# A change to a kernel

A Trainium2 kernel in raw Bass. Each change is traced through the code before it is run; then its result is given, and at the end why.

## The inputs

The reference program's inputs, by name, type and shape:

~~~text
x: float32 [4, 512, 256]
ctx_1024: float32 [4, 512, 256]
fside_BxSxS2_0: float32 [4, 512, 512]
mask_BxSxS2_ik1: int32 [4, 512, 512]
L0_attn_a_param: float32 [256]
L0_attn_w_in: float32 [8, 32, 32]
L0_attn_w_a: float32 [8, 32, 32]
L0_xattn_in_proj_w: float32 [768, 256]
L0_xattn_in_proj_b: float32 [768]
L0_xattn_out_w: float32 [256, 256]
L0_xattn_out_b: float32 [256]
L0_ffn_W_fc: float32 [1024, 256]
L0_ffn_b_fc: float32 [1024]
L0_ffn_A_fc: float32 [16, 256]
L0_ffn_B_fc: float32 [1024, 16]
L0_ffn_W_proj: float32 [256, 1024]
L0_ffn_b_proj: float32 [256]
L0_ffn_A_proj: float32 [16, 1024]
L0_ffn_B_proj: float32 [256, 16]
L1_attn_in_proj_weight: float32 [768, 256]
L1_attn_in_proj_bias: float32 [768]
L1_attn_out_proj_weight: float32 [256, 256]
L1_attn_out_proj_bias: float32 [256]
L1_xattn_wq_k: float32 [256, 256]
L1_xattn_wq_b: float32 [256]
L1_xattn_wk_k: float32 [256, 256]
L1_xattn_wk_b: float32 [256]
L1_xattn_wv_k: float32 [256, 256]
L1_xattn_wv_b: float32 [256]
L1_xattn_wo_k: float32 [256, 256]
L1_xattn_wo_b: float32 [256]
L1_ffn_g1: float32 [256]
L1_ffn_Wq: float32 [256, 256]
L1_ffn_Wdkv: float32 [256, 128]
L1_ffn_Wuk: float32 [128, 256]
L1_ffn_Wuv: float32 [128, 256]
L1_ffn_Wo: float32 [256, 256]
L1_ffn_g2: float32 [256]
L1_ffn_gate_w: float32 [256, 8]
L1_ffn_w1: float32 [8, 256, 512]
L1_ffn_w2: float32 [8, 512, 256]
~~~

## The kernel

This version passes the check below. Parts that the changes do not touch are left out, as marked.

~~~python
import concourse.bass as bass
from concourse import mybir
from contextlib import ExitStack
F32 = mybir.dt.float32
BF16 = mybir.dt.bfloat16
F16 = mybir.dt.float16
I32 = mybir.dt.int32
U32 = mybir.dt.uint32
ALU = mybir.AluOpType
ACT = mybir.ActivationFunctionType
AX = mybir.AxisListType
P = 128
NB, S, D = 4, 512, 256
H, HD = 16, 16
NT = S // P
NC = D // P
G, J = 4, 4
F = 1024
NF = F // P
R = 16
LAT = 128
NE, EH = 8, 512
# ... lines 23 to 29 left out
NEG = -998244352.0
LOWEST = -3.0e38
RMAX = bass.bass_isa.ReduceOp.max
Q_PARTS = (0, 0, 1, 1, 0, 2)
K_PARTS = (0, 1, 0, 1, 2, 0)
ROWS = len(Q_PARTS) * HD
Q_SLOPE = ROWS
K_SLOPE = ROWS + 3
ALL_ROWS = ROWS + 9
CLAMPED = {h: (0 if h < 7 else 1 if h < 9 else 2, 2 if h % 2 == 0 else 1) for h in range(11)}
# ... lines 40 to 45 left out
CLAMP_COLS = _at
# ... lines 47 to 59 left out
FFN_AT = PACK_AT["fc"][0]
GATES_END = PACK_AT["l0_qb"][0]
QKV = 3 * NC * D
QKVO = QKV + NC * D
CONST = {"ident": 0, "tri_q": P, "tri_k": 2 * P, "clamp_ident": 3 * P}
CONST_COLS = 4 * P
BATCHES = ((0, 1), (2, 3))
TILES = [(2 * S * len(batch) - NE) // P + NE for batch in BATCHES]
WEIGHT_SLOTS = 3
KEPT_FROM = 10
PACKED = 8
GATHERS = 4
# ... lines 72 to 80 left out
WINDOW, ALIBI, MASKED, CAUSAL = range(4)
UNITS = 4 * NB
QUADS = {WINDOW: 1, ALIBI: NT, MASKED: NT, CAUSAL: NT}
S_BANKS = (0, 1)
T_BANKS = (2, 3, 4)
V_BANK = 5
SIDE_BANKS = (6, 7)
LATE_BANKS = S_BANKS + T_BANKS + (V_BANK,)
PROBS = 3
GROUPED = 2
MAXIMA = 4
def kind_of(u):
    return u // NB
def quads(u):
# ... lines 95 to 100 stand in the diff
FAMILY = {"RS": "LS", "RZ": "LZ", "FS": "LS", "FZ": "LZ"}
FINAL = [[(0, 1, 2, 3)]] * (NB - 1) + [[(0, 1, 2), (3,)]]
NORM_AFTER = {WINDOW: 1, ALIBI: 3, MASKED: 4}
def batch_of(b):
# ... lines 105 to 121 stand in the diff
            ffn += [("LS", b, 2), ("LZ", b, 2)]
        if a == CAUSAL:
# ... lines 124 to 132 stand in the diff
        else:
            later += [("RS", b, 6), ("RZ", b, 6), ("HT", b, 0), ("HT", b, 1), ("RO", b), ("RA", b), ("RK", b)]
            if b == 0:
                loads += [("RC",)]
# ... lines 137 to 164 left out
        for g in range(G):
            score += [("S", u, g, s, n) for s in range(quads(u)) for n in range(J)] + [("P", u, g)]
            turned += [("M", u, g)]
            for s in range(quads(u)):
                keys += [("T", u, g, s, n) for n in range(J)]
                if a == MASKED:
                    grouped += [("E", u, g, s, 0), ("E", u, g, s, 1)]
                values += [("V", u, g, s)]
            values += [("C", u, g)]
# ... lines 174 to 180 stand in the diff
              "QK": "DVE", "VP": "DVE", "OU": "DVE", "DN": "DVE", "RO": "DVE", "EU": "DVE"}
def side_items(st):
    if st[0] == "ZT":
        return [st, st]
    return [st] if st[0] in SIDE_KINDS and not (st[0] == "DN" and st[3] > 0) else []
def late(st):
    return st[0] in ("EH", "EU", "ED") and tile_at(*st[1:]) >= KEPT_FROM
# ... lines 188 to 195 left out
def parts_of(st, rings):
    kind, rest = st[0], st[1:]
    side = []
    ring, banks = (rings["late"], LATE_BANKS) if late(st) else (rings["side"], SIDE_BANKS)
    for i in range(len(side_items(st))):
        if len(ring) + i >= len(banks):
            old = ring[i - len(banks)]
            if old[0] == "DN":
# ... lines 204 to 213 stand in the diff
        return [("DVE", 5.5, [(("QS",), "DVE"), (("LP", 1, 3), "ACT")])]
    if kind in ("WL", "WO"):
        a, = rest
# ... lines 217 to 244 stand in the diff
               4: (("OU", 2 * NB + b, 1), "DVE")}[n]
        return [("DVE", 2.5, [src]), ("POOL", 1.0, [])]
    if kind == "RS":
        b, n = rest
        src = (("LZ", b, 4), "DVE") if n == 5 else (("OU", 3 * NB + b, 1), "DVE")
# ... lines 250 to 253 left out
    if kind == "RZ":
        b, n = rest
        more = [(("TR", 3 * NB + b - 1, 1, 1), "PE") if b else (("UP", NB - 1, NF - 1), "PE")] if n == 5 else []
        return [("DVE", 2.0, [(("RS", b, n), "POOL")] + more)]
    if kind == "TR":
        u, f, c = rest
        a, b = kind_of(u), seq_of(u)
        src = {(0, 1): ("LZ", b, 0), (1, 0): ("LZ", b, 1), (1, 1): ("LZ", b, 2), (2, 1): ("LZ", b, 3), (3, 1): ("RZ", b, 5)}[a, f]
# ... lines 262 to 265 left out
    if kind == "XB":
        u, f = rest
        return [("POOL", 2.2, [(("TR", u, f, 1), "PE")])]
    if kind == "UP":
        b, m = rest
        more = [(("DN", b - 1, 1, 3), "PE")] if b else [(("QZ", 1, 1), "DVE")]
# ... lines 272 to 278 stand in the diff
        out = [("PE", 2 * mm, side + [(("GE", b, j // 2), "ACT")] + more)]
        return out + ([("DVE", 0.65, [(("XB", NB + b, 0), "POOL")])] if j == 3 else [])
    if kind == "LT":
        u, = rest
        return [("PE", 2 * mm, side + [(("TR", u, 1, 1), "ACT")]), ("ACT", 0.6, [(("VP", u - 1, 1), "PE")])]
    if kind == "QK":
# ... lines 285 to 307 stand in the diff
        b, i = rest
        room = {0: [(("DN", NB - 1, 1, 3), "PE")], 1: [(("T", 2 * NB - 1, G - 1, NT - 1, J - 1), "PE")]}
        more = ([(("MN", b, i - 1), "ACT")] if i else
                room.get(b, [(("V", 2 * NB + b - 2, G - 1, NT - 1), "PE"), (("S", 2 * NB + b - 2, G - 1, NT - 1, J - 1), "DVE")]))
        return [("SP", 0.5, more, 3.5)]
    if kind == "MN":
        b, i = rest
        return [("ACT", 1.95, [(("ML", b, i), "SP")])]
    if kind == "S":
        u, g, s, n = rest
# ... lines 318 to 324 stand in the diff
        if a == CAUSAL:
            pe = 0.055 * (s + 2)
        dve = 0.6 if a in (WINDOW, ALIBI) else 0.67 if a == MASKED else 0.07 + 0.133 * (s + 1)
# ... lines 328 to 335 left out
    if kind == "M":
        u, g = rest
        ring = rings["t"]
        room = [(ring[-len(T_BANKS)], "ACT")] if len(ring) >= len(T_BANKS) else []
# ... lines 340 to 342 left out
    if kind == "T":
# ... lines 344 to 346 left out
        room = [(ring[-len(T_BANKS)], "ACT")] if len(ring) >= len(T_BANKS) else []
        more = [(("M", u, g), "SP")]
# ... lines 349 to 357 left out
        slot = []
        if n == 0 and len(rings["q"]) >= PROBS:
            slot = [(("V",) + rings["q"][-PROBS], "PE")]
        if (u, g, s, n) == (0, 0, 0, 0):
            slot = [(("LP", 1, 3), "PE")]
        return [("PE", pe, room + more), ("ACT", act, slot)]
    if kind == "E":
        u, g, s, h = rest
        q = NT * g + s
        more = [(("ML", seq_of(u), 2), "SP")]
# ... lines 368 to 370 left out
    if kind == "V":
        u, g, s = rest
        a = kind_of(u)
        more = [(("T", u, g, s, J - 1), "ACT"), (("VP", u, 1), "DVE")]
# ... lines 375 to 380 left out
    if kind == "C":
        u, g = rest
        i = G * u + g - 2
        more = [(("C", i // G, i % G), "SP"), (("R", i // G, i % G), "DVE")] if i >= 0 else []
# ... lines 385 to 390 left out
    if kind == "N":
        u, c = rest
        return [("DVE", 1.5, [(("R", u, 2 * c + 1), "SP"), (("C", u, 2 * c + 1), "SP")])]
    if kind == "OU":
        u, v = rest
# ... lines 396 to 402 stand in the diff
        return [("PE", 0.6, side + [(("RZ", b, 6), "DVE")]), ("ACT", 0.6, [(("RO", b - 1), "PE")] if b else [])]
    if kind == "RO":
# ... lines 405 to 416 stand in the diff
        k, = rest
        return [("PE", 0.3, side + [(("RK", b), "DVE") for b in BATCHES[k]] + [(("RC",), "SP")]), ("DVE", 6.0, [])]
    if kind == "SX":
        b, t = rest
        return [("POOL", 2.54, [(("RB", batch_of(b)), "DVE")], 1.3)]
    if kind == "EA":
        last = (UNITS - 1, G - 1, NT - 1, J - 1)
        return [("SP", 0.8, [(("T",) + last, "PE"), (("S",) + last, "PE")], 1.6)]
    if kind in ("EW", "EX", "EH", "EU", "ED"):
        k, i = rest[:2]
        at = tile_at(k, i)
        if kind == "EW":
            room = [(tile_steps(("EU", "ED")[rest[2]], at - WEIGHT_SLOTS), "PE")] if at >= WEIGHT_SLOTS else []
            return [("SP", 1.0, [(("RB", k), "DVE"), (("V", 3 * NB - 1, G - 1, NT - 1), "PE")] + room, 1.6)]
        if kind == "EX":
            room = [(tile_steps("EH", at - 2), "PE")] if at > 1 else []
            return [("SP", 0.5, [(("SX", BATCHES[k][-1], NT - 1), "POOL")] + room, 0.6)]
        last = [(("S", UNITS - 1, G - 1, NT - 1, J - 1), "DVE"), (("C", UNITS - 1, G - 1), "ACT")] if late(st) else []
        if kind == "EH":
            return [("PE", 0.3, side + last + [(("EX", k, i), "SP")]), ("ACT", 0.4, [(tile_steps("EU", at - 2), "PE")] if at > 1 else [])]
# ... lines 437 to 440 left out
        more = 0.0 if at < KEPT_FROM else 0.8 if at == KEPT_FROM or i % PACKED == 0 else 0.2
# ... lines 442 to 483 left out
    if st[0] in ATTENTION:
        return LAG.get(st[0], 0.0) + LAG.get((st[0], kind_of(st[1])), 0.0)
    if st[0] in EXPERTS:
# ... lines 487 to 490 left out
    heads = [0] * len(strands)
# ... lines 492 to 508 left out
        st = strands[i][heads[i]]
# ... lines 510 to 525 left out
        if st[0] in ("M", "T"):
# ... lines 527 to 535 left out
    for i, st in enumerate(order):
        if st[0] == "S":
            rings["s"].append((i, st))
        elif st[0] in ("M", "T"):
# ... lines 540 to 550 left out
    for i, before, begin, end in pe_runs:
# ... lines 552 to 595 left out
QUAD_AT = {st: i for i, st in enumerate(QUAD_ITEMS)}
NORMS = [st for st in ORDER if st[0] in ("LS", "RS")]
def nth(*st):
    return COUNT[st]
def norm_before(st):
    mine = [x for x in NORMS[:NORMS.index(st)] if norm_buffer(x[2]) == norm_buffer(st[2])]
# ... lines 602 to 608 left out
def decoder(nc, ins, out):
    ctx = ExitStack()
    with ctx:
        def sb(name, shape, dt=F32):
            return ctx.enter_context(nc.sbuf_tensor(name, shape, dt))
        def sem(name):
            return ctx.enter_context(nc.semaphore(name))
        pack = sb("pack", [P, FFN_AT])
        const = sb("const", [P, CONST_COLS], BF16)
# ... lines 618 to 621 left out
        ct = sb("ct", [P, NC, S])
        of_expert = sb("of_expert", [P, H * S])
        qs, ks = (of_expert[:, i * H * S // 2:(i + 1) * H * S // 2].bitcast(BF16).rearrange("p (h s) -> p h s", h=H) for i in range(2))
# ... lines 625 to 627 left out
        rest = sb("rest", [P, NC, S])
        parts = sb("parts", [P, 2, 3, NC, S], BF16)
# ... lines 630 to 633 left out
        sums = [sb(f"sums{i}", [P, J * S // P]) for i in range(2)]
        wa = sb("wa", [P, QKVO])
# ... lines 636 to 647 left out
        half = sb("half", [P, NT])
# ... lines 649 to 660 left out
        def side_bank(*st, i=0):
            if late(st):
                return bank(LATE_BANKS[LATE_AT[st] % len(LATE_BANKS)])
            return bank(SIDE_BANKS[(SIDE_AT[st] + i) % len(SIDE_BANKS)])
# ... lines 665 to 676 left out
        clamp = room_b[:, 0:CLAMP_COLS // 2].bitcast(F16)
# ... lines 678 to 688 left out
        slots = [room_a[:, 0:2048], room_a[:, 2048:4096], room_b[:, 0:2048]]
        w1 = [slot[:, 0:NC * EH].rearrange("p (c n) -> p c n", c=NC) for slot in slots]
# ... lines 691 to 705 left out
        lora = prob[0:R, :, :, :].rearrange("p i j s -> p (i j s)")[:, 0:2 * (D + F)]
# ... lines 707 to 722 left out
        s_ffnw = sem("ffn_weights_loaded")
        s_lora = sem("lora_loaded")
        s_const = [sem(f"constants_{i}_loaded") for i in range(4)]
        s_in = [sem(f"input_{b}_loaded") for b in range(NB)]
# ... lines 727 to 734 stand in the diff
        s_kept = sem("all_experts_loaded")
        s_consts = sem("routing_constants_loaded")
        s_zf = sem("places_zeroed")
        s_sx = [sem(f"batch_{k}_sorted") for k in range(len(BATCHES))]
        s_ex = [sem(f"sorted_tokens_{i}_loaded") for i in range(2)]
# ... lines 740 to 772 left out
        s_tr = sem("turned")
# ... lines 774 to 784 left out
        s_f = sem("rest_ready")
        s_p1 = sem("second_part_ready")
        s_p2 = sem("third_part_ready")
# ... lines 788 to 795 left out
        s_t = sem("key_major_ready")
# ... lines 797 to 821 left out
        s_edc = sem("expert_down_copied")
        s_ea = sem("expert_added")
        def side_freed(st):
            freed = {"LP": s_lpc, "GT": s_gate, "ZT": s_zc, "TR": s_xt, "LT": s_lat, "UP": s_hid, "HT": s_htc, "QK": s_f,
# ... lines 826 to 839 stand in the diff
            sp.dma_start(const[:, :], ins["const"]).then_inc(s_const[0], 16)
# ... lines 841 to 847 stand in the diff
                sp.dma_start(xg[b], ins["x"][b]).then_inc(s_in[b], 16)
            for st in ORDER:
                kind = st[0]
                if kind == "WL":
                    a = st[1]
                    sp.wait_ge(s_vp, nth("VP", NB * a - 1, 1))
                    sp.dma_start(wa[:, 0:QKV], ins["attention"][a][:, 0:QKV]).then_inc(s_wa, 16)
                elif kind == "WO":
                    a = st[1]
                    sp.wait_ge(s_ou, nth("OU", NB * a - 1, 1))
                    sp.dma_start(wa[:, QKV:QKVO], ins["attention"][a][:, QKV:QKVO]).then_inc(s_wo, 16)
                elif kind == "CL":
                    u = st[1]
                    sp.wait_ge(s_vp, nth("VP", u - 1, 1))
# ... lines 862 to 880 stand in the diff
                        sp.wait_ge(s_mn, nth("MN", b, i - 1))
                    elif b == 0:
                        sp.wait_ge(s_dn, DOWN[NB - 1, 1])
                    elif b == 1:
                        sp.wait_ge(s_s, nth("S", 2 * NB - 1, G - 1, NT - 1, J - 1))
                        sp.wait_ge(s_t, nth("T", 2 * NB - 1, G - 1, NT - 1, J - 1))
# ... lines 887 to 889 left out
                    dst, src = masks(b)[2], ("mask", "mask_t", "group")[i]
                    sp.dma_start(dst if i == 2 else dst.bitcast(I32), ins[src][b]).then_inc(s_ml[b % 2][i], 16)
                elif kind == "M":
# ... lines 893 to 895 left out
                    sp.dma_start(qs[at:at + 3, J * g:J * g + J, :], mrow[g % 2][:, :]).then_inc(s_md[g % 2], 16)
                elif kind == "C":
# ... lines 898 to 900 left out
                    sp.dma_start(sums[i][:, :], oraw[i][HD:P:32, :]).then_inc(s_spread[i], 16)
                    if u:
                        sp.wait_ge(s_ou, nth("OU", u - 1, 1))
                    for n in range(J):
                        at = 64 * i + HD * n
                        sp.dma_start(otc[at:at + HD, g // 2, :], oraw[i][32 * n:32 * n + HD, :]).then_inc(s_packed[i], 16)
                elif kind == "R":
# ... lines 908 to 910 left out
                    before = 2 * u + g // 2 - 1
                    if before >= 0:
                        sp.wait_ge(s_o, nth("N", before // 2, before % 2))
                    sp.dma_start(rs[64 * i:64 * i + 64:HD, :], sums[i][:, :]).then_inc(s_rows[i], 16)
                elif kind == "ZF":
                    k = st[1]
                    sp.wait_ge(s_zero, 1)
                    sp.dma_start(xs[k].rearrange("(i p) n -> p i n", p=P), y2[:, 0:1, :].to_broadcast([P, TILES[k], D])).then_inc(s_zf, 16)
                elif kind == "RC":
                    sp.wait_ge(s_hid, nth("UP", NB - 1, NF - 1))
# ... lines 921 to 925 left out
                elif kind == "EW":
                    k, i, j = st[1:]
                    at = tile_at(k, i)
                    slot = at % WEIGHT_SLOTS
# ... lines 930 to 964 left out
        def _(pe):
# ... lines 966 to 975 left out
            for st in ORDER:
# ... lines 977 to 1062 left out
                elif kind == "LT":
                    u = st[1]
                    pe.wait_ge(s_xt, nth("TR", u, 1, 1))
                    sum_of(side_bank(*st), [(w3("m_lat", NC)[:, n, :], xt[:, n, :]) for n in range(NC)]).then_inc(s_lt, 1)
                elif kind == "QK":
# ... lines 1068 to 1072 left out
                    src, n_in = xt, NC
                    if o and a in (WINDOW, MASKED):
                        pe.wait_ge(s_ct, 16 * (nth("CL", u) + 1 if u else 1))
                        src = ct
                    if o and a == CAUSAL:
                        pe.wait_ge(s_lat, nth("LT", u))
                        src, n_in = lat, 1
                    sum_of(side_bank(*st), [(weight(o)[:, n, c * P:(c + 1) * P], src[:, n, :]) for n in range(n_in)]).then_inc(s_qk, 1)
                elif kind == "VP":
                    u, v = st[1:]
                    a = kind_of(u)
                    src, n_in = {WINDOW: (ct, NC), ALIBI: (xt, NC), MASKED: (ct, NC), CAUSAL: (lat, 1)}[a]
# ... lines 1085 to 1095 left out
                elif kind == "S":
                    u, g, s, n = st[1:]
                    a, h, at = kind_of(u), J * g + n, S_AT[st]
                    dst = score_bank(*st)
                    if at == 0:
# ... lines 1101 to 1107 stand in the diff
                    if a == WINDOW:
                        for q in range(NT):
                            t = slice(q * P, (q + 1) * P)
                            i = pe.matmul(dst[:, t], qs[0:rows, h, t], ks[0:rows, h, t], start=True, stop=True)
                    elif a == CAUSAL:
                        pe.matmul(dst[:, 0:(s + 1) * P], qs[0:rows, h, t], ks[0:rows, h, 0:(s + 1) * P], start=True, stop=False)
                        i = pe.matmul(dst[:, t], identb, tri_q, start=False, stop=True)
# ... lines 1115 to 1122 stand in the diff
                            i = pe.matmul(dst[:, (s - d) * P:(s - d + 1) * P], clamp[:, col:col + P], clamp_ident,
                                          start=False, stop=(m == len(fix) - 1))
                    i.then_inc(s_s, 1)
                elif kind in ("M", "T"):
# ... lines 1127 to 1130 left out
                    if kind == "M":
                        u, g = st[1:]
                        slot = (G * u + g) % MAXIMA
# ... lines 1134 to 1141 left out
                    rows = ALL_ROWS if a == ALIBI else ROWS + 3
# ... lines 1143 to 1148 left out
                    else:
                        lo = s * P if a == CAUSAL else 0
                        first, m_of = CLAMPED.get(h, (NT, 0)) if a == ALIBI else (NT, 0)
# ... lines 1152 to 1165 left out
                elif kind == "V":
                    u, g, s = st[1:]
                    a = kind_of(u)
                    slot, v_in, dst = QUAD_AT[st] % PROBS, va[u % 2], bank(V_BANK)
# ... lines 1170 to 1259 left out
        def _(act):
# ... lines 1261 to 1268 left out
            for st in ORDER:
# ... lines 1270 to 1298 left out
                elif kind == "RS":
                    b, n = st[1:]
                    i_ = norm_buffer(n)
                    before = norm_before(st)
                    if before:
                        act.wait_ge(s_rstd, COUNT[before])
                    if n == 5:
                        act.wait_ge(s_norm, nth("LZ", b, 4))
                    else:
                        act.wait_ge(s_res, nth("OU", 3 * NB + b, 1))
                    src = x[b] if n == 5 else h2[b]
                    for t in range(NT):
                        if before or t:
                            act.wait_ge(s_squares, NT * nth_of(st, "RS") - NT + t)
                        act.activation(sq[:, :], src[:, t, :], ACT.Square, accum_out=ve[:, i_, t:t + 1]).then_inc(s_squares, 1)
                elif kind == "TR":
                    u, f, c = st[1:]
                    act.wait_ge(s_tr, COUNT[st])
                    if f == 0 and u > NB:
                        act.wait_ge(s_up, nth("UP", seq_of(u) - 1, NF - 1))
                    elif f == 0:
                        act.wait_ge(s_quant, nth("QZ", 1, 1))
                    elif u:
                        act.wait_ge(s_qk, nth("QK", u - 1, 1, 1))
                        act.wait_ge(s_vp, nth("VP", u - 1, 1))
                    act.activation((xt if f else yt)[:, c, :], side_bank(*st), ACT.Copy).then_inc(s_xt, 1)
                elif kind == "UP":
# ... lines 1326 to 1329 left out
                    else:
                        act.wait_ge(s_quant, nth("QZ", 1, 1))
                    act.activation(hid[:, m, :], side_bank(*st), ACT.Identity, bias=w("fc_b")[:, m:m + 1]).then_inc(s_hid, 1)
                elif kind == "GE":
                    b, i_ = st[1:]
                    act.wait_ge(s_hid, nth("UP", b, 4 * i_ + 3))
                    act.activation(hid[:, 4 * i_:4 * i_ + 4, :], hid[:, 4 * i_:4 * i_ + 4, :], ACT.Gelu).then_inc(s_ge, 1)
                elif kind == "LT":
# ... lines 1338 to 1340 left out
                    act.activation(ct[:, 0, :], side_bank(*st), ACT.Copy).then_inc(s_lat, 1)
                elif kind == "QK":
                    u, o, c = st[1:]
# ... lines 1344 to 1357 stand in the diff
                    act.activation(masks(b)[i_], masks(b)[2].bitcast(I32), ACT.Copy, bias=NEG, scale=-NEG).then_inc(s_mn, 1)
                elif kind == "M":
                    u, g = st[1:]
# ... lines 1361 to 1363 left out
                    act.activation(mrow[g % 2][:, :], key_bank(*st)[0:3 * J, :].bitcast(BF16)[:, 0:S], ACT.Copy).then_inc(s_mc, 1)
                elif kind == "T":
# ... lines 1366 to 1372 left out
                    act.wait_ge(s_t, COUNT[st])
                    act.activation(prob[:, quad % PROBS, n, lo:S], key_bank(*st)[:, lo:S], ACT.Exp).then_inc(s_exp, 1)
                elif kind == "C":
                    u, g = st[1:]
                    i_ = g % 2
                    before = 2 * u + g // 2
                    act.wait_ge(s_pv, nth("V", u, g, quads(u) - 1))
                    if before:
                        act.wait_ge(s_spread[i_], 16 * before)
                        act.wait_ge(s_packed[i_], 16 * J * before)
                    act.activation(oraw[i_][:, :], bank(V_BANK), ACT.Copy).then_inc(s_oc, 1)
                elif kind == "HT":
                    b, c = st[1:]
                    act.wait_ge(s_ht, COUNT[st])
                    if b:
                        act.wait_ge(s_ro, nth("RO", b - 1))
                    else:
                        act.wait_ge(s_zf, 16 * len(BATCHES))
                    act.activation(ht[:, c, :], side_bank(*st), ACT.Copy).then_inc(s_htc, 1)
# ... lines 1392 to 1480 left out
        def _(dve):
# ... lines 1482 to 1504 left out
            for st in ORDER:
# ... lines 1506 to 1515 left out
                elif kind == "QZ":
# ... lines 1517 to 1526 left out
                    dve.tensor_tensor(q_, q_, wt, ALU.subtract).then_inc(s_v, mine.one())
# ... lines 1528 to 1532 left out
                elif kind == "WS":
                    a = st[1]
                    wq = wa[:, 0:NC * D]
# ... lines 1536 to 1540 left out
                    dve.tensor_scalar(wq, wq, QSCALE, None, ALU.mult).then_inc(s_ws, 1)
                elif kind == "SQ":
                    b = st[1]
                    dve.wait_ge(s_dec, nth("DC", b))
# ... lines 1545 to 1550 stand in the diff
                    dve.scalar_tensor_tensor(tg[:, 0, :, :], tg[:, 0, :, :], 1.0, xg[b][:, :, :], ALU.add, ALU.mult).then_inc(s_v, mine.one())
                elif kind == "SC":
                    b = st[1]
                    gx, run = tg[:, 0, :, :], tg[:, 1, :, :]
# ... lines 1555 to 1561 left out
                    dve.wait_ge(s_gt, nth("GT", b, 0, 1))
                    dve.wait_ge(s_gt, nth("GT", b, 1, 1))
                    dve.tensor_tensor(xg[b][:, :, :], xg[b][:, :, :], run, ALU.add).then_inc(s_rg, 1)
                elif kind == "LS":
                    b, n = st[1:]
                    i_ = norm_buffer(n)
                    if n == 0:
                        dve.wait_ge(s_zc, nth("ZT", b))
                    elif n == 2:
                        dve.wait_ge(s_down, DOWN[b, 1])
                    else:
                        dve.wait_ge(s_res, nth("OU", NB * {1: WINDOW, 3: ALIBI, 4: MASKED}[n] + b, 1))
# ... lines 1574 to 1584 left out
                elif kind == "LZ":
                    b, n = st[1:]
                    i_ = norm_buffer(n)
                    dve.wait_ge(s_rstd, nth("LS", b, n))
# ... lines 1589 to 1591 left out
                elif kind == "RZ":
                    b, n = st[1:]
                    i_ = norm_buffer(n)
                    src, dst, gain = (x[b], y, "g1") if n == 5 else (h2[b], h2[b], "g2")
                    if n == 5 and b:
                        dve.wait_ge(s_tr, nth("TR", 3 * NB + b - 1, 1, 1))
                    elif n == 5:
                        dve.wait_ge(s_up, nth("UP", NB - 1, NF - 1))
# ... lines 1600 to 1603 left out
                elif kind == "DN" and st[3] == 3:
                    b, v = st[1:3]
                    dst = x[b][:, 2 * v:2 * v + 2, :].rearrange("p t n -> p (t n)")
                    dve.wait_ge(s_dn, DOWN[b, v])
                    dve.wait_ge(s_xb, nth("XB", NB + b, 0))
# ... lines 1609 to 1627 stand in the diff
                    dve.wait_ge(s_vp, COUNT[st])
                    if u > 1:
                        dve.wait_ge(s_pv, nth("V", u - 2, G - 1, quads(u - 2) - 1))
                    src = side_bank(*st).rearrange("p (t h d) -> p t h d", t=2, h=H)
# ... lines 1632 to 1638 left out
                elif kind == "S":
                    u, g, s, n = st[1:]
                    a, src, slot = kind_of(u), score_bank(*st), (G * u + g) % MAXIMA
# ... lines 1642 to 1652 left out
                elif kind == "P":
                    u, g = st[1:]
                    slot = (G * u + g) % MAXIMA
                    m, p3 = mx[:, slot, :, :], mp[:, slot, :, :, :]
                    dve.wait_ge(s_max, nth("S", u, g, quads(u) - 1, J - 1))
                    if G * u + g >= MAXIMA:
                        before = G * u + g - MAXIMA
                        dve.wait_ge(s_mt, nth("M", before // G, before % G))
                    dve.tensor_scalar(p3[:, :, 0, :], m, -1.0, None, ALU.mult).then_inc(s_v, mine.one())
                    dve.wait_ge(s_v, mine.count)
                    dve.scalar_tensor_tensor(mr[:, :, :], m, -1.0, p3[:, :, 0, :], ALU.mult, ALU.subtract).then_inc(s_v, mine.one())
# ... lines 1664 to 1733 left out
                        dve.tensor_tensor(r1, r1, w("before"), ALU.mult).then_inc(s_v, mine.one())
# ... lines 1735 to 1818 left out
                elif kind == "EU":
                    at = tile_at(*st[1:])
                    slot = eh[at % 2].rearrange("p m s -> p (m s)")
                    dve.wait_ge(s_th, at + 1)
                    dve.scalar_tensor_tensor(slot, slot, 1.0, side_bank(*st), ALU.add, ALU.mult).then_inc(s_es, 1)
                elif kind == "CA":
                    b, t = st[1:]
                    for j in range(2):
                        n = 2 * (nth("CA", b, t) - 1) + j
                        if batch_of(b) == 0:
                            at = 2 * (nth("CG", b, t) - 1) + j
                            src = gathered[at % GATHERS]
                            dve.wait_ge(s_cg[at % GATHERS], 16 * (at // GATHERS + 1))
                        else:
                            at = NT * BATCHES[1].index(b) + t
                            src = late_rows[2 * at + j]
# ... lines 1835 to 1837 left out
                        dve.scalar_tensor_tensor(x[b][:, t, :], src, share[:, j, b, t:t + 1], x[b][:, t, :], ALU.mult, ALU.add).then_inc(s_ea, 1)
# ... lines 1839 to 1850 left out
                elif kind == "FZ":
                    b, f = st[1:]
                    dve.wait_ge(s_rstd, nth("FS", b, f))
                    for t in FINAL[b][f]:
                        i = dve.tensor_scalar(x[b][:, t, :], x[b][:, t, :], mv[:, 2, t, 0:1], rstd[:, 2, t:t + 1], ALU.subtract, ALU.mult)
# ... lines 1856 to 1863 stand in the diff
        return np.ascontiguousarray(m.reshape(m.shape[0] // P, P, -1).transpose(1, 0, 2)).reshape(P, -1)
    def column(v):
        return np.ascontiguousarray(v.reshape(-1, P).T)
    def everywhere(v):
# ... lines 1868 to 1874 left out
    w0, b0 = i["L0_xattn_in_proj_w"], i["L0_xattn_in_proj_b"]
    w1, b1 = i["L1_attn_in_proj_weight"], i["L1_attn_in_proj_bias"]
    p = {
# ... lines 1878 to 1880 left out
        "proj": rows(i["L0_ffn_W_proj"].T), "proj_b": everywhere(i["L0_ffn_b_proj"]),
        "m_lat": rows(i["L1_ffn_Wdkv"]), "g1": everywhere(i["L1_ffn_g1"]), "g2": everywhere(i["L1_ffn_g2"]),
        "router": rows(i["L1_ffn_gate_w"]), "ident": np.eye(P, dtype=np.float32),
# ... lines 1884 to 1903 stand in the diff
        return np.ascontiguousarray(a.reshape(NB, a.shape[1] // P, P, a.shape[2]).transpose(0, 2, 1, 3))
    return {
        "pack": pack, "attention": np.stack([np.concatenate(m, 1) for m in attention]),
# ... lines 1907 to 1909 left out
        "mask": tiles(i["mask_BxSxS2_ik1"]), "mask_t": tiles(i["mask_BxSxS2_ik1"].transpose(0, 2, 1)),
# ... lines 1911 to 1913 left out
def constants(np):
# ... lines 1915 to 1925 left out
    k_rows = np.concatenate([one, np.stack(in_parts(-line)), one])
    clamp = np.zeros((P, CLAMP_COLS), np.float16)
# ... lines 1928 to 1933 left out
    const = np.concatenate([np.eye(P), np.where(k > q, NEG, 0.0), np.where(q > k, NEG, 0.0)], 1).astype(bf16)
    clamp_ident = (np.eye(P) / CLAMP_SCALE).astype(np.float16)
    const = np.concatenate([const, clamp_ident.view(bf16)], 1)
# ... lines 1937 to 1945 left out
def kernel(**inputs):
# ... lines 1947 to 1951 left out
    ins = {name: nc.dram_tensor(f"in_{name}", a.shape, mybir.dt.from_np(a.dtype), kind="ExternalInput").ap()
# ... lines 1953 to 1958 left out
~~~

## The check

Each version is built for the chip and then run in the instruction-level simulator with its race detector on. The run must end, and the outputs must be finite and agree with the reference within bounds. A version can fail by a data race, a semaphore race, a deadlock, NaN or inf, wrong values, a read of memory that it has not written, or a refusal by the build. The simulator fills memory that was never written with NaN and refuses most reads of bytes that still belong to an earlier tile.

## Change 1, to the kernel above

~~~diff
--- before.py
+++ after.py
@@ -95,6 +95,12 @@
     return QUADS[kind_of(u)]
 def seq_of(u):
     return u % NB
+def pieces(u):
+    return range(G) if kind_of(u) == CAUSAL else range(0, G, 2)
+def piece_of(u, g):
+    return max(i for i in pieces(u) if i <= g)
+def last_of_piece(u, g):
+    return max(i for i in range(G) if piece_of(u, i) == g)
 def corrections(h, q):
     first, n = CLAMPED.get(h, (NT, 0))
     return [(d, CLAMP_AT[h] + m * (S - first * P) + (d - first) * P) for d in range(first, q + 1) for m in range(n)]
@@ -105,17 +111,20 @@
     return [k for k, batch in enumerate(BATCHES) if b in batch][0]
 def norm_buffer(n):
     return {0: 0, 2: 0, 5: 0}.get(n, 1)
+FIRST_LOADS = {"gates": 1.2, "x0": 2.4, "half": 0.1, "lora": 0.9, "pack": 6.2, "wa": 3.6, "ct": 2.4, "const": 0.6, "x1": 2.4, "k_rows": 0.9,
+               "one_rows": 0.3, "ffn": 9.4, "wo": 1.2, "x2": 2.4, "x3": 2.4}
 def streams():
     before, later, ops, score, turned, keys, grouped, values, recips, normal = ([] for _ in range(10))
     mask, loads, outs, routes, rows, experts, weights, sums, quant, ffn, kept, added, normed = ([] for _ in range(13))
     quant += [("LP", n, k) for n in range(2) for k in range(4)] + [("QM",), ("QS",)]
     quant += [("QZ", n, k) for n in range(2) for k in range(2)]
+    first = [("IN", name) for name in FIRST_LOADS]
     loads += [("WS", 0)]
     for u in range(UNITS):
         a, b = kind_of(u), seq_of(u)
         if a == WINDOW:
             before += [("GT", b, 1, 0), ("GT", b, 1, 1), ("DC", b), ("GT", b, 0, 0), ("GT", b, 0, 1), ("SQ", b), ("ST", b),
-                       ("SC", b), ("ZT", b), ("LS", b, 0), ("LZ", b, 0)]
+                       ("SG", b), ("SC", b), ("ZT", b), ("LS", b, 0), ("LZ", b, 0)]
         if a == ALIBI:
             ffn += [("TR", u, 0, 0), ("TR", u, 0, 1), ("XB", u, 0)] + [("UP", b, m) for m in range(NF)]
             ffn += [("GE", b, 0), ("GE", b, 1)] + [("DN", b, v, j) for v in range(2) for j in range(4)]
@@ -124,9 +133,10 @@
             before += [("RS", b, 5), ("RZ", b, 5)]
         before += [("TR", u, 1, 0), ("TR", u, 1, 1)]
         before += [("XB", u, 1)] if a != CAUSAL else [("LT", u)]
-        before += [("QK", u, 0, 0), ("QK", u, 0, 1), ("SL", u, 0), ("QK", u, 1, 0), ("QK", u, 1, 1), ("SL", u, 1)]
+        for c in range(NC):
+            before += [("QK", u, 0, c), ("QK", u, 1, c), ("SL", u, c)]
         before += [("VP", u, 0), ("VP", u, 1)]
-        ops += [("OP", u, 0), ("OP", u, 1)]
+        ops += [("OP", u, g, o) for g in pieces(u) for o in (1, 0)]
         later += [("OU", u, 0), ("OU", u, 1)]
         if a != CAUSAL:
             later += [("LS", b, NORM_AFTER[a]), ("LZ", b, NORM_AFTER[a])]
@@ -174,7 +184,7 @@
             recips += [("R", u, g)]
         normal += [("N", u, 0), ("N", u, 1)]
     kept += [("EA", e) for e in range(NE)]
-    return [kept, added, normed, ops, turned, values, recips, normal, loads, outs, mask, weights, rows, before, later, routes, sums, grouped,
+    return [first, kept, added, normed, ops, turned, values, recips, normal, loads, outs, mask, weights, rows, before, later, routes, sums, grouped,
             keys, score, quant, ffn, experts]
 SIDE_KINDS = ("LP", "GT", "TR", "LT", "QK", "VP", "OU", "UP", "DN", "HT", "RO", "RB", "EH", "EU", "ED")
 FREES_SIDE = {"LP": "ACT", "GT": "ACT", "ZT": "ACT", "TR": "ACT", "LT": "ACT", "UP": "ACT", "HT": "ACT", "EH": "ACT", "ED": "ACT", "RB": "DVE",
@@ -204,10 +214,14 @@
                 old = old[:3] + (3,)
             side += [(old, FREES_SIDE[old[0]])]
     mm = 0.92
+    def loaded(*names):
+        return [(("IN", name), "SP") for name in names]
+    if kind == "IN":
+        return [("SP", 0.5, [], FIRST_LOADS[rest[0]])]
     if kind == "LP":
-        return [("PE", 2 * mm, side), ("ACT", 0.6, [])]
+        return [("PE", 2 * mm, side + loaded("lora")), ("ACT", 0.6, [])]
     if kind == "QM":
-        return [("DVE", 4.5, []), ("POOL", 4.0, [])]
+        return [("DVE", 4.5, loaded("ffn")), ("POOL", 4.0, [])]
     if kind == "QS":
         return [("DVE", 0.5, [(("QM",), "POOL")])]
     if kind == "QZ":
@@ -217,28 +231,31 @@
         return [("SP", 0.5, [(("VP", NB * a - 1, 1), "PE") if kind == "WL" else (("OU", NB * a - 1, 1), "PE")], 2.6 if kind == "WL" else 0.9)]
     if kind == "WS":
         a, = rest
-        return [("DVE", 0.4, [(("WL", a), "SP")] if a else [])]
+        return [("DVE", 0.4, [(("WL", a), "SP")] if a else loaded("wa", "pack"))]
     if kind == "CL":
         u, = rest
         return [("SP", 0.5, [(("VP", u - 1, 1), "PE")], 1.8)]
     if kind == "GT":
         b, gi, c = rest
-        return [("PE", mm, side), ("ACT", 0.6, [(("SC", b - 1), "DVE")] if b else [])]
+        return [("PE", mm, side + loaded("gates", f"x{b}")), ("ACT", 0.6, [(("SC", b - 1), "DVE")] if b else [])]
     if kind == "DC":
         b, = rest
         return [("ACT", 1.6, [(("GT", b, 1, 1), "ACT")])]
     if kind == "SQ":
         b, = rest
-        return [("DVE", 3.1, [(("DC", b), "ACT"), (("GT", b, 0, 1), "ACT")])]
+        return [("DVE", 1.8, [(("DC", b), "ACT")])]
     if kind == "ST":
         b, = rest
-        return [("ACT", 1.4 + 2.6, [(("SQ", b), "DVE")])]
+        return [("ACT", 2.6, [(("SQ", b), "DVE")])]
+    if kind == "SG":
+        b, = rest
+        return [("DVE", 1.25, [(("GT", b, 0, 1), "ACT")])]
     if kind == "SC":
         b, = rest
         return [("DVE", 4.8, [(("ST", b), "ACT")])]
     if kind == "ZT":
         b, = rest
-        return [("PE", 2 * mm, side + [(("SC", b), "DVE")]), ("ACT", 1.2, [])]
+        return [("PE", 2 * mm, side + [(("SC", b), "DVE")] + loaded("pack")), ("ACT", 1.2, [])]
     if kind == "LS":
         b, n = rest
         src = {0: (("ZT", b), "ACT"), 1: (("OU", b, 1), "DVE"), 2: (("DN", b, 1, 3), "DVE"), 3: (("OU", NB + b, 1), "DVE"),
@@ -272,7 +289,7 @@
         return [("PE", 2 * mm, side + [(("TR", NB + b, 0, 1), "ACT")]), ("ACT", 0.65, more)]
     if kind == "GE":
         b, i = rest
-        return [("ACT", 1.9 + 1.3 * (i + 1), [(("UP", b, 4 * i + 3), "ACT")])]
+        return [("ACT", 1.7 + 0.6 * (i + 1), [(("UP", b, 4 * i + 3), "ACT")])]
     if kind == "DN":
         b, v, j = rest
         more = [(("QZ", 1, 1), "DVE")] if b == 0 else []
@@ -285,23 +302,25 @@
         u, o, c = rest
         a = kind_of(u)
         more = [(("WS", a), "DVE")] + ([(("CL", u), "SP")] if o and u and a in (WINDOW, MASKED) else [])
+        more += loaded("ct") if o and not u else []
         more += [(("LT", u), "ACT")] if o and a == CAUSAL else [(("TR", u, 1, 1), "ACT")]
-        room = [(("OP", u - 1, 0), "SP"), (("OP", u - 1, 1), "SP")] if u else []
+        room = [(("OP", u - 1, piece_of(u - 1, g), o), "SP") for g in (2 * c, 2 * c + 1)] if u else []
         return [("PE", (1 if o and a == CAUSAL else 2) * mm, side + more), ("ACT", 0.7, room), ("DVE", 0.65, [])]
     if kind == "SL":
-        u, o = rest
-        return [("ACT", 1.05, [(("QK", u, o, 1), "DVE")]), ("DVE", 1.15, [])]
+        u, c = rest
+        return [("ACT", 1.05, [(("QK", u, 1, c), "DVE"), (("QK", u, 0, c), "DVE")]), ("DVE", 1.15, [])]
     if kind == "VP":
         u, v = rest
         a = kind_of(u)
         more = [(("LT", u), "ACT")] if a == CAUSAL else ([(("CL", u), "SP")] if u else []) if a != ALIBI else [(("TR", u, 1, 1), "ACT")]
         room = [(("V", u - 2, G - 1, quads(u - 2) - 1), "PE")] if u > 1 else []
-        return [("PE", (1 if a == CAUSAL else 2) * mm, side + more), ("DVE", 0.85, room)]
+        return [("PE", (1 if a == CAUSAL else 2) * mm, side + more), ("DVE", 0.8, room)]
     if kind == "OP":
-        u, h = rest
-        more = [(("T", u - 1, 2 * h + 1, quads(u - 1) - 1, J - 1), "PE")] if u else []
+        u, g, o = rest
+        last = last_of_piece(u, g)
+        more = [(("T", u - 1, last, quads(u - 1) - 1, J - 1), "PE")] if u else []
         more += [(("AL",), "SP")] if u == NB else []
-        return [("SP", 6.5, [(("SL", u, 0), "DVE"), (("SL", u, 1), "DVE")] + more, 11.5)]
+        return [("SP", 3.3, [(("SL", u, g // 2), "DVE")] + more, 2.9 * (last - g + 1))]
     if kind == "AL":
         return [("SP", 0.5, [(("SC", NB - 1), "DVE")], 6.5)]
     if kind == "ML":
@@ -318,7 +337,7 @@
         a = kind_of(u)
         ring = rings["s"]
         room = [(ring[-len(S_BANKS)], "DVE")] if len(ring) >= len(S_BANKS) else []
-        more = [(("OP", u, g // 2), "SP")]
+        more = [(("OP", u, piece_of(u, g), o), "SP") for o in range(2)] + (loaded("const", "k_rows", "one_rows") if not u else [])
         pe = 0.23
         if a == ALIBI:
             pe += 0.056 * len(corrections(J * g + n, s))
@@ -396,7 +415,7 @@
         a, b = kind_of(u), seq_of(u)
         more = [(("XB", u, 1), "POOL")] if a != CAUSAL else []
         more += [(("V", 3 * NB - 1, G - 1, NT - 1), "PE")] if a == CAUSAL else []
-        load = [(("WO", a), "SP")] if a else []
+        load = [(("WO", a), "SP")] if a else loaded("wo")
         return [("PE", 2 * mm, side + [(("N", u, 1), "DVE")] + load), ("DVE", 1.3 if a == CAUSAL else 0.65, more)]
     if kind == "HT":
         b, c = rest
@@ -405,12 +424,12 @@
         b, = rest
         return [("PE", 2.1, side + [(("HT", b, 1), "ACT")]), ("DVE", 0.25, [])]
     if kind == "RA":
-        return [("DVE", 1.3, [(("RO",) + rest, "DVE")]), ("ACT", 1.6, [])]
+        return [("DVE", 1.3, [(("RO",) + rest, "DVE")]), ("ACT", 2.4, [])]
     if kind == "RK":
         return [("DVE", 4.2, [(("RA",) + rest, "ACT"), (("VP", 3 * NB - 1, 1), "PE")])]
     if kind == "ZF":
         k, = rest
-        return [("POOL", 0.3, [(("QZ", 1, 1), "DVE")]), ("SP", 0.5, [(("OP", NB + k, 1), "SP")], 0.6 * TILES[k])]
+        return [("POOL", 0.3, [(("QZ", 1, 1), "DVE")]), ("SP", 0.5, [(("OP", NB + k, piece_of(NB + k, G - 1), 0), "SP")], 0.6 * TILES[k])]
     if kind == "RC":
         return [("SP", 0.5, [(("VP", 2 * NB - 1, 1), "DVE"), (("XB", 2 * NB - 1, 1), "POOL"), (("UP", NB - 1, NF - 1), "ACT")], 0.6)]
     if kind == "RB":
@@ -727,8 +746,9 @@
         s_ct = sem("context_loaded")
         s_wa = sem("attention_weights_loaded")
         s_wo = sem("output_weights_loaded")
-        s_alibi = [sem(f"alibi_{i}_loaded") for i in range(3)]
-        s_op = [sem(f"operands_of_half_{h}_loaded") for h in range(2)]
+        s_clamp = sem("clamp_loaded")
+        s_alibi = [sem(f"alibi_of_quarter_{g}_loaded") for g in range(G)]
+        s_op = [sem(f"operands_of_quarter_{g}_loaded") for g in range(G)]
         s_ml = [[sem(f"mask_{i}_of_{b}_loaded") for i in range(3)] for b in range(2)]
         s_e1 = [sem(f"expert_up_{i}_loaded") for i in range(WEIGHT_SLOTS)]
         s_e2 = [sem(f"expert_down_{i}_loaded") for i in range(WEIGHT_SLOTS)]
@@ -826,14 +846,16 @@
                      "VP": s_va, "OU": s_res, "DN": s_down, "RO": s_lg, "RB": s_rbc, "EH": s_hx, "EU": s_es, "ED": s_edc}[st[0]]
             return freed, DOWN[st[1:3]] if st[0] == "DN" else COUNT[st]
         DOWN = {st[1:3]: i + 1 for i, st in enumerate(x for x in ORDER if x[0] == "DN" and x[3] == 3)}
-        def op_count(u, h):
-            return 16 * 2 * len(Q_PARTS) * (u + 1)
+        def op_ready(u, g):
+            mine = piece_of(u, g)
+            return s_op[mine], 16 * 2 * len(Q_PARTS) * sum(mine in pieces(v) for v in range(u + 1))
         block = ctx.enter_context(nc.Block())
         @block.sync
         def _(sp):
             sp.dma_start(pack[:, 0:GATES_END], ins["pack"][:, 0:GATES_END]).then_inc(s_gw, 16)
             sp.dma_start(xg[0], ins["x"][0]).then_inc(s_in[0], 16)
             sp.dma_start(half[:, :], ins["half"]).then_inc(s_const[1], 16)
+            sp.dma_start(lora, ins["lora"]).then_inc(s_lora, 16)
             sp.dma_start(pack[:, GATES_END:FFN_AT], ins["pack"][:, GATES_END:FFN_AT]).then_inc(s_pack, 16)
             sp.dma_start(wa[:, 0:QKV], ins["attention"][0][:, 0:QKV]).then_inc(s_wa, 16)
             sp.dma_start(ct[:, :, :], ins["c"][0]).then_inc(s_ct, 16)
@@ -841,7 +863,6 @@
             sp.dma_start(xg[1], ins["x"][1]).then_inc(s_in[1], 16)
             sp.dma_start(ks[ROWS:ALL_ROWS, :, :], ins["k_rows"]).then_inc(s_const[2], 16)
             sp.dma_start(qs[K_SLOPE:K_SLOPE + 3, :, :], ins["one_rows"]).then_inc(s_const[3], 16)
-            sp.dma_start(lora, ins["lora"]).then_inc(s_lora, 16)
             sp.dma_start(room_a[:, :], ins["pack"][:, FFN_AT:]).then_inc(s_ffnw, 16)
             sp.dma_start(wa[:, QKV:QKVO], ins["attention"][0][:, QKV:QKVO]).then_inc(s_wo, 16)
             for b in range(2, NB):
@@ -862,19 +883,20 @@
                     sp.dma_start(ct[:, :, :], ins["c"][seq_of(u)]).then_inc(s_ct, 16)
                 elif kind == "AL":
                     sp.wait_ge(s_rg, nth("SC", NB - 1))
-                    sp.dma_start(clamp, ins["clamp"]).then_inc(s_alibi[2], 16)
+                    sp.dma_start(clamp, ins["clamp"]).then_inc(s_clamp, 16)
                 elif kind == "OP":
-                    u, h = st[1:]
-                    sp.wait_ge(s_p2, nth("SL", u, 0))
-                    sp.wait_ge(s_p2, nth("SL", u, 1))
+                    u, g, o = st[1:]
+                    last = last_of_piece(u, g)
+                    sp.wait_ge(s_p2, nth("SL", u, g // 2))
                     if u:
-                        sp.wait_ge(s_t, nth("T", u - 1, 2 * h + 1, quads(u - 1) - 1, J - 1))
-                    heads = slice(H // 2 * h, H // 2 * (h + 1))
-                    for o, dst, slots in ((1, ks, K_PARTS), (0, qs, Q_PARTS)):
-                        for slot in range(len(slots)):
-                            sp.dma_start(dst[slot * HD:(slot + 1) * HD, heads, :], parts[:, o, slots[slot], h, :]).then_inc(s_op[h], 16)
-                    if u == NB:
-                        sp.dma_start(qs[Q_SLOPE:Q_SLOPE + 3, heads, :], ins["q_rows"][:, heads, :]).then_inc(s_alibi[h], 16)
+                        sp.wait_ge(s_t, nth("T", u - 1, last, quads(u - 1) - 1, J - 1))
+                    heads = slice(J * g, J * last + J)
+                    rows = slice(J * HD * (g % 2), J * HD * (last % 2 + 1))
+                    dst, slots = ((qs, Q_PARTS), (ks, K_PARTS))[o]
+                    for slot in range(len(slots)):
+                        sp.dma_start(dst[slot * HD:(slot + 1) * HD, heads, :], parts[rows, o, slots[slot], g // 2, :]).then_inc(s_op[g], 16)
+                    if u == NB and o == 0:
+                        sp.dma_start(qs[Q_SLOPE:Q_SLOPE + 3, heads, :], ins["q_rows"][:, heads, :]).then_inc(s_alibi[g], 16)
                 elif kind == "ML":
                     b, i = st[1:]
                     if i:
@@ -1101,7 +1123,7 @@
                         for i in range(4):
                             pe.wait_ge(s_const[i], 16)
                     rows = ALL_ROWS - 3 if a == ALIBI else ROWS
-                    pe.wait_ge(s_op[g // 2], op_count(u, g // 2))
+                    pe.wait_ge(*op_ready(u, g))
                     if at >= len(S_BANKS):
                         pe.wait_ge(s_max, COUNT[S_ITEMS[at - len(S_BANKS)]])
                     t = slice(s * P, (s + 1) * P)
@@ -1115,8 +1137,8 @@
                     elif a == MASKED:
                         i = pe.matmul(dst, qs[0:rows, h, t], ks[0:rows, h, :], start=True, stop=True)
                     else:
-                        pe.wait_ge(s_alibi[g // 2], 16)
-                        pe.wait_ge(s_alibi[2], 16)
+                        pe.wait_ge(s_alibi[piece_of(u, g)], 16)
+                        pe.wait_ge(s_clamp, 16)
                         fix = corrections(h, s)
                         i = pe.matmul(dst, qs[0:rows, h, t], ks[0:rows, h, :], start=True, stop=not fix)
                         for m, (d, col) in enumerate(fix):
@@ -1344,14 +1366,14 @@
                     a = kind_of(u)
                     act.wait_ge(s_qk, COUNT[st])
                     if u:
-                        for h in range(2):
-                            act.wait_ge(s_op[h], op_count(u - 1, h))
+                        for g in (2 * c, 2 * c + 1):
+                            act.wait_ge(*op_ready(u - 1, g))
                     bias = 0.0 if a == CAUSAL else (K_BIAS if o else Q_BIAS)[a][:, c:c + 1]
                     act.activation(parts[:, o, 0, c, :], side_bank(*st), ACT.Identity, bias=bias).then_inc(s_p0, 1)
                 elif kind == "SL":
-                    u, o = st[1:]
-                    act.wait_ge(s_f, nth("QK", u, o, 1))
-                    act.activation(parts[:, o, 1, :, :], rest[:, :, :], ACT.Copy).then_inc(s_p1, 1)
+                    u, c = st[1:]
+                    act.wait_ge(s_f, nth("QK", u, 1, c))
+                    act.activation(parts[:, :, 1, c, :], rest[:, :, :], ACT.Copy).then_inc(s_p1, 1)
                 elif kind == "MN":
                     b, i_ = st[1:]
                     act.wait_ge(s_ml[b % 2][i_], 16 * (b // 2 + 1))
@@ -1545,6 +1567,8 @@
                     dve.tensor_tensor(stp, dec, dec, ALU.mult).then_inc(s_v, mine.one())
                     dve.wait_ge(s_v, mine.count)
                     dve.tensor_scalar(stp, stp, 1.0, None, ALU.min).then_inc(s_sq, 1)
+                elif kind == "SG":
+                    b = st[1]
                     dve.wait_ge(s_gate, nth("GT", b, 0, 0))
                     dve.wait_ge(s_gate, nth("GT", b, 0, 1))
                     dve.wait_ge(s_in[b], 16)
@@ -1609,19 +1633,19 @@
                     dve.tensor_tensor(dst, side_bank("DN", b, v, 0), dst, ALU.add).then_inc(s_down, 1)
                 elif kind == "QK":
                     u, o, c = st[1:]
-                    a, src, dst, first = kind_of(u), side_bank(*st), rest[:, c, :], parts[:, o, 0, c, :]
+                    a, src, dst, first = kind_of(u), side_bank(*st), rest[:, o, :], parts[:, o, 0, c, :]
                     dve.wait_ge(s_p0, COUNT[st])
-                    if (u, o) != (0, 0):
-                        dve.wait_ge(s_p2, nth("SL", u, 0) if o else nth("SL", u - 1, 1))
+                    if (u, c) != (0, 0):
+                        dve.wait_ge(s_p2, nth("SL", u, 0) if c else nth("SL", u - 1, 1))
                     if a == CAUSAL:
                         i = dve.tensor_tensor(dst, src, first, ALU.subtract)
                     else:
                         i = dve.scalar_tensor_tensor(dst, src, (K_BIAS if o else Q_BIAS)[a][:, c:c + 1], first, ALU.add, ALU.subtract)
                     i.then_inc(s_f, 1)
                 elif kind == "SL":
-                    u, o = st[1:]
+                    u, c = st[1:]
                     dve.wait_ge(s_p1, COUNT[st])
-                    dve.tensor_tensor(parts[:, o, 2, :, :], rest[:, :, :], parts[:, o, 1, :, :], ALU.subtract).then_inc(s_p2, 1)
+                    dve.tensor_tensor(parts[:, :, 2, c, :], rest[:, :, :], parts[:, :, 1, c, :], ALU.subtract).then_inc(s_p2, 1)
                 elif kind == "VP":
                     u, v = st[1:]
                     a = kind_of(u)
@@ -1856,8 +1880,8 @@
                     i.then_inc(s_norm, 1)
 def nth_of(st, kind):
     return [x for x in ORDER if x[0] == kind].index(st) + 1
-def by_heads(np, v):
-    a = v.reshape(v.shape[:-1] + (NC, H // NC, HD))
+def by_heads(np, v, a):
+    a = v.reshape(v.shape[:-1] + (len(pieces(NB * a)), -1, HD))
     return np.ascontiguousarray(np.swapaxes(a, -1, -2)).reshape(v.shape)
 def lay_out(np, i):
     def rows(m):
@@ -1884,20 +1908,20 @@
         "before": everywhere(np.tril(np.ones((NE, NE), np.float32), -1)),
     }
     attention = []
-    for name, wq, wk, wv, wo, bq, bk, bv, bo in (
-        ("l0", w0[:D].T, w0[D:2 * D].T, w0[2 * D:].T, i["L0_xattn_out_w"].T,
+    for a, name, wq, wk, wv, wo, bq, bk, bv, bo in (
+        (WINDOW, "l0", w0[:D].T, w0[D:2 * D].T, w0[2 * D:].T, i["L0_xattn_out_w"].T,
          b0[:D], b0[D:2 * D], b0[2 * D:], i["L0_xattn_out_b"]),
-        ("l1", w1[:D].T, w1[D:2 * D].T, w1[2 * D:].T, i["L1_attn_out_proj_weight"].T,
+        (ALIBI, "l1", w1[:D].T, w1[D:2 * D].T, w1[2 * D:].T, i["L1_attn_out_proj_weight"].T,
          b1[:D], b1[D:2 * D], b1[2 * D:], i["L1_attn_out_proj_bias"]),
-        ("x", i["L1_xattn_wq_k"], i["L1_xattn_wk_k"], i["L1_xattn_wv_k"], i["L1_xattn_wo_k"],
+        (MASKED, "x", i["L1_xattn_wq_k"], i["L1_xattn_wk_k"], i["L1_xattn_wv_k"], i["L1_xattn_wo_k"],
          i["L1_xattn_wq_b"], i["L1_xattn_wk_b"], i["L1_xattn_wv_b"], i["L1_xattn_wo_b"]),
     ):
-        attention.append([rows(by_heads(np, wq)), rows(by_heads(np, wk)), rows(wv), rows(wo)])
-        p |= {name + "_qb": column(by_heads(np, bq)), name + "_kb": column(by_heads(np, bk)),
+        attention.append([rows(by_heads(np, wq, a)), rows(by_heads(np, wk, a)), rows(wv), rows(wo)])
+        p |= {name + "_qb": column(by_heads(np, bq, a)), name + "_kb": column(by_heads(np, bk, a)),
               name + "_vb": everywhere(bv), name + "_ob": everywhere(bo)}
     half = np.zeros((P, D), np.float32)
-    attention.append([rows(by_heads(np, i["L1_ffn_Wq"])),
-                      np.concatenate([by_heads(np, i["L1_ffn_Wuk"]), half], 1),
+    attention.append([rows(by_heads(np, i["L1_ffn_Wq"], CAUSAL)),
+                      np.concatenate([by_heads(np, i["L1_ffn_Wuk"], CAUSAL), half], 1),
                       np.concatenate([i["L1_ffn_Wuv"], half], 1), rows(i["L1_ffn_Wo"])])
     pack = np.concatenate([p[name].reshape(P, n) for name, n in PACK], 1)
     def tiles(a):
~~~

### Trace

1. The hunks, in order.
- `pieces`, `piece_of`, `last_of_piece`: CAUSAL has pieces 0,1,2,3; the other kinds have 0,2.
- `FIRST_LOADS` and strand `first`: new `("IN", name)` items in `ORDER`.
- `streams`: new `SG`; QK order becomes (0,0),(1,0),SL 0,(0,1),(1,1),SL 1; `OP` becomes (u,g,o).
- `parts_of`: model costs and dependencies.
- Semaphores: `s_alibi` 3 to 4, new `s_clamp`, `s_op` 2 to 4.
- `op_ready` replaces `op_count`; the lora load is issued earlier.
- SP `OP`: one operand of one piece, from a partition slice of `parts`.
- PE S: new waits. ACT and DVE QK/SL: `rest[:, o, :]` and `parts[:, :, k, c, :]`.
- DVE: `SQ` is split into `SQ` and `SG`.
- Host: `by_heads` takes the kind.

2. Piece functions by hand. For u=0, `piece_of` gives 0,0,2,2 for g=0..3; `last_of_piece(0,0)`=1 and `last_of_piece(0,2)`=3. For u=12 both are the identity. No index falls outside 0..3.

3. Does the partition slice hold the heads that the DMA writes? For u=0, g=0: `heads`=0:8, `rows`=0:64*(1%2+1)=0:128. For g=2, last=3: `heads`=8:16, `rows`=0:128, c=1. For u=12: g=1 gives `rows`=64:128, heads 4:8, c=0; g=3 gives 64:128, heads 12:16, c=1. On the host, `by_heads(..., CAUSAL)` reshapes 256 columns to (4,4,16) and swaps, so column = 64g + 4d + h. In rows 64(g%2).. the local partition is 4d+h, and the destination [16 rows, 4 heads, 512] walks d then h. These agree. For the other kinds (2,8,16) is the old layout. Both `L1_ffn_Wq` and `L1_ffn_Wuk` get the CAUSAL form; V and output weights stay unpermuted. For a causal piece, element counts are 64*512 on each side. Values agree.

4. Counts on `s_op`. Each `OP` issues six DMAs of 16, so two operands give 192 = 16*2*6. `op_ready(5,1)` is s_op[0] at 192*6. `op_ready(12,1)` is s_op[1] at 192*1, since only causal units own piece 1. `op_ready(15,0)` is s_op[0] at 192*16, and `op_ready(15,3)` is 192*4. Each equals exactly what has been issued. A full count means the data landed, as the Trainium skill's DMA page says, provided no later DMA on the semaphore fills it early.

5. Can increments of u+1 satisfy a wait for u? `OP(u+1,g,o)` waits `s_p2` for SL(u+1,g//2). That SL follows ACT's QK(u+1,·,c), which ran `for g in (2 * c, 2 * c + 1): act.wait_ge(*op_ready(u - 1, g))`. So all increments of u on that semaphore have arrived first. PE's wait in S(u,g) precedes T(u,last), which `OP` also awaits through `s_t`. For u=11 to 12, `OP(12,1)` waits T(11,1), and the unit-11 reads of those heads are done. Ordered in both readers.

6. Are qs/ks overwritten while still read? The non-causal piece 0 covers heads 0:8 and waits T(u-1,1); g order makes T(u-1,0) earlier, and PE matmuls complete in program order. `OP(12,0)` writes only heads 0:4 and waits T(11,0). T's maxima derive from its S, so S reads precede too. Rows 96.. are touched by `q_rows` only at u=4, o=0, after the same wait.

7. `parts` write-after-read. ACT QK(u,o,c) writes part 0 of half c after both pieces of u-1 on that half landed, with both operands in the count. ACT SL follows on the same queue; DVE SL waits `s_p1`. With CAUSAL, QK(13,0,0) waits s_op[0] and s_op[1]. Nothing in flight still reads half 0.

8. `rest` now indexes operand rather than half; both dimensions are 2. First trip u=0: QK(0,0,0) and QK(0,1,0) fill `rest[:,0]` and `rest[:,1]` without a wait, nothing being pending in the printed steps. ACT SL(0,0) waits `s_f` for QK(0,1,0), the second of the pair. QK(0,·,1) waits `s_p2` >= SL(0,0), and DVE SL itself came after `s_p1`, so both readers are finished. Middle trip: QK(5,·,0) waits SL(4,1). Last: QK(15,·,1) waits SL(15,0). Shapes are [P,2,512] against `parts[:, :, 1, c, :]`, an ordinary free-dimension stride.

9. Does `OP` read all three parts of half c? It needs SL(u,c) on DVE. Part 2 is that instruction; part 1 was awaited through `s_p1`; part 0 through `s_p0` in DVE QK. The dropped wait on the other SL concerned the other half only.

10. Users of the last QK: TR waits `nth("QK", u - 1, 1, 1)`, still the fourth in the new order, so `xt` and `ct` remain protected.

11. Could `ORDER` put a waiter before its producer? The model gives QK(u,o,c) only the `OP` of its own o, while the machine waits for both operands. Strand `ops` lists o=1 then o=0, and QK(u,0,c), first in its strand, depends on o=0; both `OP`s thus precede it. S lists both operands in the model. `OP` model and code have the same SL and T terms. ALIBI S reads s_alibi[0] or [2], raised by `OP(4,g,0)`, and `s_clamp` by AL. No cycle appears.

12. `SG`: it carries `s_gate` for GT(b,0,0) and (b,0,1) and `s_in[b]`, the waits removed from `SQ`; `SQ` needs only `dec`. ST waits on `s_sq`, whose increment is unchanged. SC comes after SG on DVE; its opening waits are left out, but SG still increments `s_v` through `mine`, so a wait on `mine.count` would include it. GT(b+1,0) is modelled behind SC(b).

13. `lora` occupies `prob`, first rewritten by T's Exp after LP; loading it earlier adds no earlier owner in the printed lines. `IN` items need no engine branch; the real loads are at the head of SP. Whether a left-out branch or LAG lookup trips on a string argument is not printed. Four more semaphores against the 256 on the core, of which some are reserved: the total cannot be formed.

14. The riskiest new access is the rewrite of `parts` half c while quarter DMAs of the previous unit may still read it; `act.wait_ge(*op_ready(u - 1, g))` over both quarters closes it. No printed line yields a fault, so the forecast is a pass, with the residue in left-out lines.

Verdict before the run: it passes the check (chance of passing: 84 in 100).

### Result

The version passed the check.

## Why change 1 passed

A near version deadlocked:

~~~text
DeadlockException: Deadlock detected!
simulate(): machine quiescent with 9 timeline(s) still parked — deadlock:
  Core 0: PE is stuck at I-5282 (EventSemaphore, just before kernel.py:1143): alibi_of_quarter_1_loaded (Sem117) is 0 and must be >= 16. Nothing found on this core adds to it.
  Core 0: SP is stuck at I-424 (DMACopy, kernel.py:918): maximum_copied (Sem213) is 16 and must be >= 17. ACT I-18950 (Activation, kernel.py:1386) would add 1, but comes 1 instruction after I-18949, where ACT is stuck; 47 more instructions would add to it.
[cut]
~~~

From that version to this one:

~~~diff
--- before.py
+++ after.py
@@ -1138,5 +1138,5 @@
                         i = pe.matmul(dst, qs[0:rows, h, t], ks[0:rows, h, :], start=True, stop=True)
                     else:
-                        pe.wait_ge(s_alibi[g], 16)
+                        pe.wait_ge(s_alibi[piece_of(u, g)], 16)
                         pe.wait_ge(s_clamp, 16)
                         fix = corrections(h, s)
~~~

`s_alibi` now has `G` = 4 semaphores, but `OP` raises one per piece. `if u == NB and o == 0:` runs in unit 4 (ALIBI), where `pieces(4)` is 0 and 2, so only `s_alibi[0]` and `s_alibi[2]` each receive 16. PE's S loop runs g = 0..3. `pe.wait_ge(s_alibi[piece_of(u, g)], 16)` maps those to 0, 0, 2, 2, so every wait has a producer. `s_op` is indexed the same way through `op_ready`.

The near version's `s_alibi[g]` passes at g = 0 and stops at g = 1. Its message says so: `alibi_of_quarter_1_loaded` is 0, must be >= 16, and "Nothing found on this core adds to it". SP's wait on `maximum_copied` is likely downstream: the ACT instruction that would add to it comes after one where ACT is itself stuck. Index 3 would have had no producer either (not run).

The rule comes from code and message: a wait needs a semaphore that some issued instruction raises. The other new index spaces agree: rows, heads and weight columns use the same piece functions. `parts` is protected by `act.wait_ge(*op_ready(u - 1, g))`. The pass settles nothing about the chip.

The trace in hindsight. The forecast was right. Step 11 decided it: "ALIBI S reads s_alibi[0] or [2], raised by `OP(4,g,0)`", which is the near version's point. Step 14 ranked the `parts` rewrite as riskiest instead.

Step 5 is false where it says "PE's wait in S(u,g) precedes T(u,last), which `OP` also awaits": `OP(12,0)` awaits T(11,0), whereas unit 11's piece 0 ends at T(11,1). Order on `s_op[0]` there rests on the ACT waits that the step also cites.

Step 7's "both pieces of u-1 on that half" holds only after causal units; others have one piece per half.

Step 9's last sentence is false of the old code: there SL(u,o) covered one operand over both halves (`parts[:, o, 1, :, :]`), so the dropped wait concerned the other operand. It may go because SL(u,c) now covers both operands of one half.

Step 10's reason serves `xt` only: TR writes `xt` or `yt`, while CL reloads `ct` behind `sp.wait_ge(s_vp, nth("VP", u - 1, 1))`.

The pass settles step 13's doubt about `IN` strings and semaphores, and step 12's about SC's opening, for this checker; both rested on left-out lines.

To carry over. When a semaphore list is re-indexed more finely than the loads that raise it, list which indices are really incremented for each kind of unit, and check that every wait maps its loop index onto one of them.
